# A change to a kernel

A Trainium2 kernel in raw Bass. Each change is traced through the code before it is run; then its result is given, and at the end why.

## The inputs

From the reference program:

~~~python
kernel_name = 'mk_decoder_postln_d1_seqx_r4_b64eb7'
~~~

The reference program's inputs, by name, type and shape:

~~~text
x: float32 [16, 256, 256]
ctx_1024: float32 [16, 256, 256]
L0_attn_w_qkv: float32 [768, 256]
L0_attn_w_out: float32 [256, 256]
L0_xattn_wq_w: float32 [256, 256]
L0_xattn_wq_b: float32 [256]
L0_xattn_wk_w: float32 [256, 256]
L0_xattn_wk_b: float32 [256]
L0_xattn_wv_w: float32 [256, 256]
L0_xattn_wv_b: float32 [256]
L0_ffn_router_prob: float32 [4, 512, 4]
L0_ffn_norm_w: float32 [256]
L0_ffn_norm_b: float32 [256]
L0_ffn_q_w: float32 [256, 256]
L0_ffn_q_b: float32 [256]
L0_ffn_k_w: float32 [256, 256]
L0_ffn_k_b: float32 [256]
L0_ffn_v_w: float32 [256, 256]
L0_ffn_v_b: float32 [256]
L0_ffn_o_w: float32 [256, 256]
L0_ffn_o_b: float32 [256]
~~~

## The kernel

This version passes the check below. Parts that the changes do not touch are left out, as marked.

~~~python
from contextlib import ExitStack
import concourse.bass as bass
from concourse import mybir
F32 = mybir.dt.float32
BF16 = mybir.dt.bfloat16
ALU = mybir.AluOpType
ACT = mybir.ActivationFunctionType
AX = mybir.AxisListType
NB, S, D = 16, 256, 256
P = 128
H1, D1 = 16, D // 16
H3, D3 = 8, D // 8
PREFIX = 16
EPS = 1e-5
NEG = -1.0e30
STACK_ROWS = (((0, 3, 1), (3, 5, 1), (5, 6, 1)), ((1, 6, 2), (2, 5, 2), (0, 1, 1)))
MROW = 96
NESTED = ((128, 0, 0, 128), (64, 0, 128, 192), (32, 0, 192, 256), (128, 1, 0, 64))
NESTED_OUT = ((0, 128, 0, 0, 128), (0, 64, 0, 128, 256), (0, 64, 1, 0, 64), (64, 128, 1, 0, 32))
Q3_USED = (256, 192, 128, 128, 64, 64, 64, 64)
ROWS3 = 4
T3_COLS = tuple(Q3_USED[u] + Q3_USED[ROWS3 + u] for u in range(ROWS3))
def rows3(u):
    return slice(D3 * u, D3 * u + D3)
def place3(h):
    m, u = h // ROWS3, h % ROWS3
    return u, (0 if m == 0 else Q3_USED[u])
LAG = {"P": 0, "A": 1, "B": 2, "C1": 2, "C": 3}
CONST_COLS = {}
# ... lines 30 to 34 left out
CONST_W = _at
def build(nc, xT, x, ctxT, consts, w1_qkvT, w1_oT, w2_q, w2_k, w2_vT, b2, bv2, w3_qT, w3_kT, w3_vT,
          w3_oT, b3, bv3, bo3, out):
    with ExitStack() as ctx:
        def sb(name, shape, dt=F32):
            return ctx.enter_context(nc.sbuf_tensor(name, shape, dt))
        def psum(name, shape):
            return ctx.enter_context(nc.psum_tensor(name, shape, F32))
        def sem(name):
            return ctx.enter_context(nc.semaphore(name))
        stacks1_dram = nc.dram_tensor("stacks1_dram", [2, 6, D, S], BF16, kind="Internal").ap()
# ... lines 46 to 56 left out
        CST = sb("CST", [P, CONST_W])
        ident = CST[:, CONST_COLS["ident"][0]:CONST_COLS["ident"][1]]
        identb = sb("identb", [P, P], BF16)
        MASKS = {"mask_q0": ("causal",) * 4, "mask_k0": ("bandT",) * 2}
# ... lines 61 to 65 left out
        XT = sb("XT", [P, 2, S])
        XR = sb("XR", [P, 2, D])
# ... lines 68 to 73 left out
        nmaxp1 = sb("nmaxp1", [P, 2, 32], BF16)
# ... lines 75 to 81 left out
        CT = sb("CT", [P, 2, S])
        X1T, QK2 = sb("X1T", [P, 2, S]), sb("QK2", [P, 2, S])
        V2 = sb("V2", [P, 2, D])
# ... lines 85 to 91 left out
        XN = sb("XN", [P, 2, S])
# ... lines 93 to 114 left out
        xT_in, x_in, ctxT_in = sem("xT_in"), sem("x_in"), sem("ctxT_in")
# ... lines 116 to 118 left out
        proj1, scores1, mrows1, scoresT1, pv1, attn1 = (
            sem(n) for n in ("proj1", "scores1", "mrows1", "scoresT1", "pv1", "attn1"))
        proj2, attn2 = sem("proj2"), sem("attn2")
# ... lines 122 to 125 left out
        v1_ready, v2_ready, xn_ready = sem("v1_ready"), sem("v2_ready"), sem("xn_ready")
# ... lines 127 to 133 left out
        evac1, max1, msplit1, mcopy1, norm1, ln1 = (
            sem(n) for n in ("evac1", "max1", "msplit1", "mcopy1", "norm1", "ln1"))
        rec2, max2, ln2, rows2 = sem("rec2"), sem("max2"), sem("ln2"), sem("rows2")
        rowsums2 = sem("rowsums2")
# ... lines 138 to 143 left out
        FILLS = {"A2_0": ("r1", "A", max1, N_SC1, N_SC1 - 1), "A2_1": ("r0", "A", max1, N_SC1, N_SC1),
                 "C1v": ("m1", "C", v3_plain, 1, 1),
                 "V2": ("m1", "B", v2_ready, 1, 1),
                 "X1T": ("m0", "B", act2, N_ACT2, 1), "QK2": ("m0", "B", act2, N_ACT2, 3),
                 "Pq": ("a0", "P", evac1, N_EV1, 1), "S2": ("m0", "B", act2, N_ACT2, 5),
                 "C2_0": ("r0", "C", max3, N_SC3, N_SC3), "C2_1": ("r1", "C", max3, N_SC3, N_SC3),
                 "Pk": ("a1", "P", evac1, N_EV1, 2), "PT2": ("m0", "B", pT2, 1, 1),
                 "Y2": ("m0", "B", ln2, N_LN2, 2), "mT1": ("r0", "A", mcopy1, 2, 1),
                 "mT3": ("r1", "C", mcopy3, 1, 1), "Pv": ("m1", "P", v1_ready, 1, 1),
                 "C3_0": ("r0", "C", exp3, N_T3, N_T3), "C3_1": ("r1", "C", exp3, N_T3, N_T3),
# ... lines 154 to 156 left out
        BANKS = {"m0": misc[:, 0, :], "m1": misc[:, 1, :], "r0": row_ps[:, 0, :], "r1": row_ps[:, 1, :],
                 "a0": acc[:, 0].rearrange("p i q -> p (i q)"), "a1": acc[:, 1].rearrange("p i q -> p (i q)"),
                 "c0": col_ps[:, 0, :], "c1": col_ps[:, 1, :]}
        ROW_BANKS3 = ("r0", "r1", "c0", "c1")
        COL_BANKS3 = ("c0", "c1", "r0", "r1")
        COL_BANKS1 = ("c0", "c1", "r1")
        def bank_of(fill):
            return BANKS[FILLS[fill][0]]
        def fixed(t):
            return type(t) is int
        def on(stage, t):
            return not fixed(t) or 0 <= t - LAG[stage] < NB
        def draining(t):
            return fixed(t) and t - LAG["A"] >= NB
        def first_Z(t):
            return fixed(t) and t == LAG["B"]
        def early(t):
            return fixed(t) and t == 1
        def wait(eng, s, n):
            if not fixed(n) or n > 0:
                eng.wait_ge(s, n)
        def bank_free(pe, t, fill):
            order = list(FILLS)
            n = order.index(fill)
            same = [m for m in range(len(order)) if FILLS[order[m]][0] == FILLS[fill][0]]
            if not fixed(t):
                m = same[same.index(n) - 1]
                _, stage, s, per, after = FILLS[order[m]]
                pe.wait_ge(s, (t - LAG[stage] - (0 if m < n else 1)) * per + after)
                return
            for m in same:
                _, stage, s, per, after = FILLS[order[m]]
                seq = min(t - LAG[stage] - (0 if m < n else 1), NB - 1)
                if seq >= 0:
                    pe.wait_ge(s, seq * per + after)
        def steps(eng, run):
            for t in range(4):
                run(t, t % 2)
            with eng.Fori(4, NB - 3, 2) as t:
                run(t, 0)
                run(t + 1, 1)
            for t in range(NB - 2, NB + LAG["C"]):
                run(t, t % 2)
        def wait_weights(eng, t):
            if fixed(t) and t == 1:
                eng.wait_ge(weights_in, 16 * 6)
            if fixed(t) and t == 2:
                eng.wait_ge(weights3_in, 16 * 10)
        block = ctx.enter_context(nc.Block())
        @block.sync
        def _(sp):
            n = 0
            def load(dst, src, landed):
                sp.dma_start(dst, src).then_inc(landed, 16)
            def load_weights(pairs, landed):
                for dst, src in pairs:
                    load(dst[:], src.rearrange("(k p) o -> p k o", p=P), landed)
# ... lines 214 to 221 left out
            def load_weights3():
                load_weights(((W3q, w3_qT), (W3k, w3_kT), (W3v, w3_vT), (W3o, w3_oT)), weights3_in)
                load(B3[:], b3, weights3_in)
                load(B3v[:], bv3.partition_broadcast(P), weights3_in)
                sp.wait_ge(pool_ready, 8)
                for r0, r1, tile, f0, f1 in NESTED_OUT:
                    load(B3o[r0:r1, tile, f0:f1], bo3[f0:f1].partition_broadcast(r1 - r0), weights3_in)
            def run(t, odd):
                p, a, c = (t - LAG[x] for x in ("P", "A", "C"))
                def count(n):
                    return n if fixed(n) else sp.snap(n)
                def bounce_out(i, part, ready, n, wrote):
                    first, end, step = STACK_ROWS[i][part]
                    copies = len(range(first, end, step))
                    sp.wait_ge(ready, n)
                    sp.dma_start(stacks1_dram[i, first:end:step].rearrange("s (p m) t -> p s (m t)", p=P),
                                 parts1[:, i, part:part + 1, :, :].rearrange("p s m t -> p s (m t)")
                                 .broadcast_to([P, copies, 2 * S])).then_inc(wrote, 16)
                def stack(dst, i, wrote):
                    sp.wait_ge(wrote, count(48 * p + 48))
                    sp.dma_start(dst[0:MROW].rearrange("p h t -> p (h t)"), stacks1_dram[i].rearrange(
                        "s (d h) t -> (s d) (h t)", d=D1)).then_inc(stacks1_in, 16)
                def next_input():
                    if on("A", t):
                        wait(sp, proj2, count(4 * a))
                    sp.wait_ge(proj1, count(3 * p + 3))
                    sp.dma_start(XT[:], xT[:, :, bass.ds(count(p * S + S), S)]).then_inc(xT_in, 16)
                    if on("A", t):
                        sp.dma_start(CT[:], ctxT[:, :, bass.ds(count(a * S), S)]).then_inc(ctxT_in, 16)
                if on("A", t):
                    wait(sp, ln1, count((a - 1) * N_LN1 + 2))
# ... lines 253 to 270 left out
                if fixed(t) and t + 1 >= NB and on("A", t):
                    sp.wait_ge(proj2, 4 * a)
                    sp.dma_start(CT[:], ctxT[:, :, a * S:a * S + S]).then_inc(ctxT_in, 16)
                if fixed(t) and t == 0:
                    load_weights3()
# ... lines 276 to 278 left out
            steps(sp, run)
            sp.wait_ge(out_stored, 16 * NB)
        @block.gpsimd
        def _(pool):
# ... lines 283 to 288 left out
            def select(t, g, block):
                a = t - LAG["A"]
                n = 2 * g + block
                pool.wait_ge(exp1, N_T1 * a + 3 * g + 2 + block)
                nc.gpsimd.tensor_tensor(pool_fence[:, n:n + 1], minus_half[:, 0:1], minus_half[:, 0:1], ALU.add)
                if block == 0:
                    p = PT1[:, g, 0:2, :].rearrange("p f (u w q) -> p (f u) w q", u=2, w=2)[:, :, 0, :]
                else:
                    p = PT1[:, g, 2, :].rearrange("p (u q) -> p u q", u=4)
                nc.gpsimd.affine_select(p, p, [[0, 4], [1, P]], ALU.is_ge, fill_zero, base=0,
                                        channel_multiplier=-1).then_inc(select1, 1)
            fill_zero = pool.to_reg(0.0)
            def low_part(rest, parts, mid, low, i, n):
                pool.wait_ge(mid, n)
                nc.gpsimd.tensor_tensor(parts[:, i, 2, :, :].rearrange("p m t -> p (m t)"), rest[:, i, :],
                                        parts[:, i, 1, :, :].rearrange("p m t -> p (m t)"),
                                        ALU.subtract).then_inc(low, 1)
            def root(i, ready, n, seq, norms=1):
                pool.wait_ge(ready, n)
                nc.gpsimd.tensor_tensor(rstd[:, i:i + norms, :], vare[:, i:i + norms, :],
                                        minus_half[:, 0:2 * norms].rearrange("p (n q) -> p n q", q=2), ALU.pow)\
                    .then_inc(rstd_ready[i], 1)
                pool.wait_ge(rstd_ready[i], 2 * seq + 1)
                nc.gpsimd.tensor_tensor(shift[:, i:i + norms, :], rstd[:, i:i + norms, :],
                                        nmean[:, i:i + 1, :].broadcast_to([P, norms, 2]), ALU.mult)\
                    .then_inc(rstd_ready[i], 1)
# ... lines 315 to 352 left out
        def _(act):
            def mid_part(rest, parts, evac, n, mid, i):
                act.wait_ge(evac, n)
                nc.scalar.activation(parts[:, i, 1, :, :].rearrange("p m t -> p (m t)"), rest[:, i, :],
                                     ACT.Copy).then_inc(mid, 1)
            def norm_end(i, y, dst, seq, ready, root=None):
                act.wait_ge(rstd_ready[i if root is None else root], 2 * seq + 2)
                for q in range(2):
                    nc.scalar.activation(dst[:, q, :], y[:, q, :], ACT.Identity, bias=shift[:, i, q:q + 1],
                                         scale=rstd[:, i, q:q + 1]).then_inc(ready, 1)
            def biased(dst, fill):
                for m in range(2):
                    nc.scalar.activation(dst[:, m, :], bank_of(fill)[:, m * S:m * S + S],
                                         ACT.Identity, bias=Bqk[:, m:m + 1]).then_inc(act2, 1)
            def high_part(t, i, fill):
                act.wait_ge(proj1, 3 * t + 1 + i)
                wait(act, (q_out1, k_out1)[i], 48 * t)
                nc.scalar.activation(parts1[:, i, 0, :, :].rearrange("p m t -> p (m t)"), bank_of(fill),
                                     ACT.Copy).then_inc(high1, 1)
            def copy_V1(t, odd):
                act.wait_ge(proj1, 3 * t + 3)
                if fixed(t):
                    act.wait_ge(pool_ready, 1)
                wait(act, pv1, 4 * (t - LAG["A"]))
                nc.scalar.activation(V1[:, odd].rearrange("p k h e -> p (k h) e")[:, :, 0:D1],
                                     bank_of("Pv").rearrange("p (m d) -> p m d", d=D1),
                                     ACT.Copy).then_inc(v1_ready, 1)
            def run(t, odd):
                wait_weights(act, t)
                b = t - LAG["B"]
                if on("C", t):
                    norm_end(1, Y2, X2x2, t - LAG["C"], x2_ready)
                if on("C", t):
                    act.wait_ge(proj3, 4 * (t - LAG["C"]) + 4)
                    wait(act, v3_ready, t - LAG["C"])
                    nc.scalar.activation(V3_plain[:].rearrange("p m f -> p (m f)"), bank_of("C1v"),
                                         ACT.Copy).then_inc(v3_plain, 1)
                if on("B", t):
                    norm_end(0, Y1, X1, b, x1_ready)
                    act.wait_ge(proj2, 4 * b + 1)
                    nc.scalar.activation(V2[:].rearrange("p m f -> p (m f)"), bank_of("V2"),
                                         ACT.Copy).then_inc(v2_ready, 1)
                    act.wait_ge(proj2, 4 * b + 2)
                    nc.scalar.activation(X1T[:].rearrange("p m t -> p (m t)"), bank_of("X1T"),
                                         ACT.Copy).then_inc(act2, 1)
                    act.wait_ge(rows2, 3 * b + 1)
                    for q in range(2):
                        nc.scalar.activation(unused2[:, q, :], XU2[:, q, :], ACT.Copy, accum_out=rowsum2[:, q:q + 1])\
                            .then_inc(rowsums2, 1)
                    act.wait_ge(proj2, 4 * b + 3)
                    biased(QK2, "QK2")
                if on("P", t):
                    high_part(t, 0, "Pq")
                if on("B", t):
                    act.wait_ge(max2, 4 * b + 4)
                    for q, (lo, hi) in enumerate(((0, 128), (128, 384))):
                        nc.scalar.activation(P2[:].rearrange("p c k -> p (c k)")[:, lo:hi],
                                             bank_of("S2")[:, lo:hi], ACT.Exp,
                                             bias=bias2[:, q:q + 1], scale=1.0 / 16.0,
                                             accum_out=sum2[:, q:q + 1]).then_inc(act2, 1)
                if on("P", t):
                    high_part(t, 1, "Pk")
                if on("B", t):
                    act.wait_ge(attn2, 2 * b + 1)
                    nc.scalar.activation(PT2[:].rearrange("p c k -> p (c k)"), bank_of("PT2")[:, 0:384],
                                         ACT.Copy).then_inc(pT2, 1)
                a, c = t - LAG["A"], t - LAG["C"]
                if on("P", t):
                    mid_part(rest1, parts1, evac1, N_EV1 * t + 1, mid1, 0)
                for k in range(2):
                    if on("C", t):
                        for u in range(2):
                            act.wait_ge(scoresT3, N_T3 * c + 3 * k + u + 1)
                            nc.scalar.activation(PT3[:, k, u, 0:T3_COLS[u]], col_ps[:, u, 0:T3_COLS[u]], ACT.Exp,
                                                 scale=1.0 / 16.0).then_inc(exp3, 1)
                        act.wait_ge(scoresT3, N_T3 * c + 3 * k + 3)
                        nc.scalar.activation(PT3[:, k, 2:4, 0:T3_COLS[2]], row_ps[:, :, 0:T3_COLS[2]], ACT.Exp,
                                             scale=1.0 / 16.0).then_inc(exp3, 1)
# ... lines 431 to 433 left out
                for j in range(N_T1):
                    if on("B", t) and j == (7 if first_Z(t) else 2):
                        norm_end(2, Y2, Z2, b, z2_ready, root=1)
                    if on("A", t):
                        act.wait_ge(scoresT1, N_T1 * a + j + 1)
                        if j == 0:
                            wait(act, pv1, 4 * a)
                        nc.scalar.activation(PT1[:, j // 3, j % 3, :], BANKS[COL_BANKS1[j % 3]], ACT.Exp,
                                             scale=0.25).then_inc(exp1, 1)
                if on("C1", t):
                    c1 = t - LAG["C1"]
                    for i in range(2):
                        act.wait_ge(proj3, 4 * c1 + 2 + i)
                        for m in range(2):
                            nc.scalar.activation((Q3, K3)[i][:, m, :], bank_of(("C1q", "C1k")[i])[:, m * S:m * S + S],
                                                 ACT.Identity, bias=B3[:, 2 + i, m:m + 1]).then_inc(qk3_ready, 1)
                if on("C", t):
                    wait(act, out_stored, 16 * c)
                    norm_end(3, Y3, OUT, c, out_ready)
                if fixed(t) and t == 0:
                    fold2()
            def fold2():
                act.wait_ge(folded2, 1)
                nc.scalar.activation(W2qk[:].rearrange("p m j -> p (m j)"), BANKS["m0"], ACT.Copy)\
                    .then_inc(fold_ready2, 1)
                nc.scalar.activation(Wqbk[:], BANKS["m1"][:, 0:D], ACT.Copy).then_inc(fold_ready2, 1)
                nc.scalar.activation(Bqk[:], BANKS["m1"][:, D:D + 3], ACT.Copy).then_inc(fold_ready2, 1)
            steps(act, run)
        @block.vector
        def _(dve):
# ... lines 464 to 466 left out
            def prepare_constants():
                nc.vector.tensor_copy(bk_wide[:], B2[:, 1, :].unsqueeze(2).broadcast_to([P, 2, P])).then_inc(const_ready, 1)
                nc.vector.tensor_copy(identb[:], ident).then_inc(const_ready, 1)
                for n, blocks in MASKS.items():
                    for i, block_mask in enumerate(blocks):
                        nc.vector.tensor_copy(masks[n][:, i * P:i * P + P], cst(block_mask)).then_inc(const_ready, 1)
                dve.wait_ge(low1, 2)
                for i in range(2):
                    nc.vector.tensor_copy(K1[MROW:P, i, :, :], cst("pick1", MROW, P).unsqueeze(2).broadcast_to([32, H1, S]))\
                        .then_inc(const_ready, 1)
                nc.vector.tensor_copy(pick3[:], cst("pick3").unsqueeze(2).broadcast_to([P, H3, P]))\
                    .then_inc(const_ready, 1)
            def norm_stats(i, y, s):
                for q in range(2):
                    nc.vector.bn_stats(stats[:, i, q, :], y[:, q, :]).then_inc(s, 1)
            def norm_aggregate(i, s, n):
                dve.wait_ge(s, n + 2)
                nc.vector.memset(fence[:, N_SC1 + i:N_SC1 + i + 1], 0.0)
                for q in range(2):
                    nc.vector.bn_aggr(mv[:, i, q, :], stats[:, i, q, :]).then_inc(s, 1)
            def norm_moments(i, s, n):
                dve.wait_ge(s, n + 4)
                nc.vector.tensor_scalar(vare[:, i, :], mv[:, i, :, 1], EPS, None, ALU.add).then_inc(s, 1)
                nc.vector.tensor_scalar(nmean[:, i, :], mv[:, i, :, 0], -1.0, None, ALU.mult).then_inc(s, 1)
            def norm_moments_twice(i, s, n):
                dve.wait_ge(s, n + 4)
                var = mv[:, i, :, 1]
                nc.vector.tensor_scalar(vare[:, i, :], var, EPS, 0.25, ALU.add, ALU.mult).then_inc(s, 1)
                nc.vector.tensor_scalar(vare[:, i + 1, :], var, 1.0 + EPS, EPS * EPS, ALU.mult, ALU.add).then_inc(s, 1)
                nc.vector.tensor_scalar(nmean[:, i, :], mv[:, i, :, 0], -1.0, None, ALU.mult).then_inc(s, 1)
            def norm(i, y, s, base, n):
                norm_stats(i, y, s)
                norm_aggregate(i, s, base + n)
                norm_moments(i, s, base + n)
            def split_max(nmax, nmaxp, heads, maxes, n_max, split, base):
                dve.wait_ge(maxes, n_max)
                nc.vector.tensor_copy(nmaxp[:, :, 0:heads], nmax[:]).then_inc(split, 1)
                dve.wait_ge(split, base + 1)
                nc.vector.tensor_tensor(nmaxp[:, :, heads:2 * heads], nmax[:], nmaxp[:, :, 0:heads],
                                        ALU.subtract).then_inc(split, 1)
            def maxima3_first(c, us):
                for u in us:
                    dve.wait_ge(scores3, N_SC3 * c + u + 1)
                    nc.vector.tensor_reduce(nmax3[:, 0].rearrange("p (m u) -> p m u", m=2)[:, :, u],
                                            BANKS[ROW_BANKS3[u]].rearrange("p (m k) -> p m k", m=2),
                                            AX.X, ALU.max, negate=True).then_inc(max3, 1)
            def maxima3_last(c):
                dve.wait_ge(scores3, N_SC3 * c + N_SC3)
                nc.vector.tensor_reduce(nmax3[:, 1, 0:2], row_ps[:, :, 0:S], AX.X, ALU.max, negate=True)\
                    .then_inc(max3, 1)
            def split_max3(c):
                each = nmax3[:].unsqueeze(2).broadcast_to([P, 2, ROWS3, H3])
                dve.wait_ge(max3, N_SC3 * c + N_SC3)
                nc.vector.tensor_copy(nmaxp3[:, :, :, 0:H3], each).then_inc(msplit3, 1)
                dve.wait_ge(msplit3, 2 * c + 1)
                nc.vector.tensor_tensor(nmaxp3[:, :, :, H3:2 * H3], each, nmaxp3[:, :, :, 0:H3],
                                        ALU.subtract).then_inc(msplit3, 1)
            def copy_max3(c):
                dve.wait_ge(mrows3, c + 1)
                nc.vector.tensor_copy(mrow3[:], bank_of("mT3").bitcast(BF16)[:, 0:S]).then_inc(mcopy3, 1)
            def copy_max(mrow, fill, ready, n, copied):
                dve.wait_ge(ready, n)
                nc.vector.tensor_copy(mrow[MROW:P, :], bank_of(fill)[MROW:P, :].bitcast(BF16)[:, 0:S])\
                    .then_inc(copied, 1)
            def spread_max(mrow, dst, heads, copied, n):
                dve.wait_ge(copied, n)
                nc.vector.tensor_copy(dst, mrow[MROW:P, :].unsqueeze(1).broadcast_to([32, heads, S]))\
                    .then_inc(copied, 1)
            def row_maxima(j, heads, dst, scores, n, done):
                dve.wait_ge(scores, n)
                nc.vector.tensor_reduce(dst, row_ps[:, (j + 1) % 2, :].rearrange("p (h k) -> p h k", h=heads),
                                        AX.X, ALU.max, negate=True).then_inc(done, 1)
            def masked_maxima(j, nmax, scores, n):
                dve.wait_ge(scores, n)
                nc.vector.memset(fence[:, j:j + 1], 0.0)
                for u in range(2):
                    h = 2 * (j - 4) + u
                    last = nc.vector.tensor_tensor_reduce(
                        unused[:, h, :], row_ps[:, (j + 1) % 2, u * S:u * S + S], mask_last[:], -1.0, 3.0e38,
                        ALU.add, ALU.min, nmax[:, 1, h:h + 1])
                last.then_inc(max1, 1)
            def rest1_of(t, i, fill):
                dve.wait_ge(high1, 2 * t + i + 1)
                nc.vector.tensor_tensor(rest1[:, i, :], bank_of(fill), parts1[:, i, 0, :, :].rearrange(
                    "p m t -> p (m t)"), ALU.subtract).then_inc(evac1, 1)
            def divide1(a, half):
# ... lines 553 to 565 left out
            def divide3(c):
                dve.wait_ge(pv3, c + 1)
                for half, n in ((0, 0), (1, 6)):
                    places = [x for x in NESTED if x[1] == half]
                    for rows, k, t0, t1 in places:
                        nc.vector.reciprocal(rsum3[0:rows, k, t0:t1], acc[0:rows, k, 1, t0:t1]).then_inc(norm3, 1)
                    dve.wait_ge(norm3, 8 * c + n + len(places))
                    for rows, k, t0, t1 in places:
                        nc.vector.tensor_tensor(OT3[0:rows, k, t0:t1], acc[0:rows, k, 0, t0:t1],
                                                rsum3[0:rows, k, t0:t1], ALU.mult).then_inc(norm3, 1)
            def norm_XN(c1):
                dve.wait_ge(proj3, 4 * c1 + 1)
                for rows, k, t0, t1 in NESTED:
                    nc.vector.tensor_scalar(XN[0:rows, k, t0:t1], bank_of("Z")[0:rows, k * S + t0:k * S + t1],
                                            B3[0:rows, 0, k:k + 1], B3[0:rows, 1, k:k + 1],
                                            ALU.mult, ALU.add).then_inc(xn_ready, 1)
            def maxima2(b):
                dve.wait_ge(proj2, 4 * b + 4)
                for q, (lo, hi) in enumerate(((0, 128), (128, 384))):
                    nc.vector.tensor_reduce(nmax2[:, q:q + 1], bank_of("S2")[:, lo:hi], AX.X, ALU.max,
                                            negate=True).then_inc(max2, 1)
                dve.wait_ge(max2, 4 * b + 2)
                dve.wait_ge(rows2, 3 * b + 3)
                nc.vector.tensor_tensor(nmaxr2[:], nmax2[:], row2[:], ALU.subtract).then_inc(max2, 1)
                dve.wait_ge(max2, 4 * b + 3)
                nc.vector.scalar_tensor_tensor(out=bias2[:], in0=nmaxr2[:], scalar=1.0 / 16.0, in1=row2_16[:],
                                               op0=ALU.mult, op1=ALU.add).then_inc(max2, 1)
            def run(t, odd):
                wait_weights(dve, t)
                if fixed(t) and t == 1:
                    dve.wait_ge(pool_ready, 8)
                    prepare_constants()
# ... lines 598 to 600 left out
                for j in range(N_SC1):
# ... lines 602 to 605 left out
                    if on("B", t) and j == 0:
                        dve.wait_ge(attn1, b + 1)
                        dve.wait_ge(x_in, 16 * b + 16)
                        for q in range(2):
                            nc.vector.tensor_tensor(Y1[:, q, :], bank_of("A4")[:, q * D:q * D + D], XR[:, q, :],
                                                    ALU.add).then_inc(ln1, 1)
                        dve.wait_ge(ln1, N_LN1 * b + 2)
                        norm_stats(0, Y1, ln1)
                    if on("B", t) and j == 1:
                        norm_aggregate(0, ln1, N_LN1 * b + 2)
                    if on("B", t) and j == 2:
                        norm_moments(0, ln1, N_LN1 * b + 2)
                if on("A", t):
                    split_max(nmax1, nmaxp1, H1, max1, N_SC1 * a + N_SC1, msplit1, 2 * a)
                if on("C", t):
                    maxima3_first(c, (0, 1))
                if on("B", t) and draining(t):
                    maxima2(b)
                if on("C", t):
                    maxima3_first(c, (2, 3))
                if on("B", t) and not draining(t):
                    maxima2(b)
                if on("C", t):
                    maxima3_last(c)
                    split_max3(c)
                if on("P", t) and not early(t):
                    rest1_of(t, 0, "Pq")
                if on("C", t):
                    copy_max3(c)
                if on("A", t):
                    copy_max(mrow1, "mT1", mrows1, a + 1, mcopy1)
                if on("P", t) and not early(t):
                    rest1_of(t, 1, "Pk")
                if on("A", t):
                    spread_max(mrow1, Q1[MROW:P, 1 - odd, :, :], H1, mcopy1, 2 * a + 1)
                if on("B", t):
# ... lines 642 to 648 left out
                    for q in range(2):
                        nc.vector.scalar_tensor_tensor(out=Y2[:, q, :], in0=bank_of("Y2")[:, q * D:q * D + D],
                                                       scalar=rsum2[:, q:q + 1], in1=X1b[:, q, :],
                                                       op0=ALU.mult, op1=ALU.add).then_inc(ln2, 1)
# ... lines 653 to 655 left out
                    norm_moments_twice(1, ln2, N_LN2 * b + 2)
                if on("C1", t) and draining(t):
                    norm_XN(c1)
                if on("C", t):
                    divide3(c)
                if on("C1", t) and not draining(t):
                    norm_XN(c1)
                if on("C", t):
# ... lines 664 to 676 left out
        def _(pe):
            mm = nc.tensor.matmul
            def tokens_by_feature(fill, w, xt, i, cols=S):
                m, k = i // 2, i % 2
                n = S if k == 0 else cols
                return mm(bank_of(fill)[:, m * S:m * S + n], w[:, k, m * P:m * P + P], xt[:, k, 0:n],
                          start=(k == 0), stop=(k == 1), skip_group_check=True)
            def features_by_token(fill, w, xt, q, parts=range(2)):
                for k in parts:
                    last = mm(bank_of(fill)[:, q * D:q * D + D], xt[:, k, q * P:q * P + P], w[:, k, 0:D],
                              start=(k == 0), stop=(k == 1))
                return last
            def turn(fill, src):
                for k in range(2):
                    for q in range(2):
                        last = nc.tensor.transpose(bank_of(fill)[:, k * S + q * P:k * S + q * P + P],
                                                   src[:, q, k * P:k * P + P], ident)
                return last
            def project(t, fill, ready, n, w, xt, i, done):
                if i == 0:
                    pe.wait_ge(ready, n)
                    bank_free(pe, t, fill)
                last = tokens_by_feature(fill, w, xt, i)
                if i == 3:
                    last.then_inc(done, 1)
            def Z(t):
                c = t - LAG["C1"]
                pe.wait_ge(z2_ready, 2 * c + 2)
                bank_free(pe, t, "Z")
                turn("Z", Z2).then_inc(proj3, 1)
            def C1_qk(t, fill, w):
                c = t - LAG["C1"]
                pe.wait_ge(xn_ready, 4 * c + 4)
                bank_free(pe, t, fill)
                for i in range(4):
                    last = tokens_by_feature(fill, w, XN, i, P)
                last.then_inc(proj3, 1)
            def C1_v(t):
                bank_free(pe, t, "C1v")
                bank = bank_of("C1v")
                mm(bank[:, 0:D], XN[:, 0, 0:P], W3v[:, 0, :], start=True, stop=False)
                mm(bank[:, 0:D], XN[:, 1, 0:P], W3v[:, 1, :], start=False, stop=True)
                mm(bank[:, D:2 * D], XN[:, 0, P:S], W3v[:, 0, :], start=True, stop=True).then_inc(proj3, 1)
            def A2_scores(t, j, q1, k1):
# ... lines 721 to 739 left out
                last.then_inc(scores1, 1)
            def keep_busy(n, bank):
                for _ in range(n):
                    mm(BANKS[bank], idle_work[:, 0:P], idle_work[:], start=True, stop=True)
            def C2_first(t):
# ... lines 745 to 748 left out
                if fixed(t):
                    wait(pe, exp1, N_T1 * (min(t - LAG["A"], NB)))
                else:
                    pe.wait_ge(exp1, N_T1 * (t - LAG["A"]))
                for m in range(2):
# ... lines 754 to 758 left out
            def C2_last(t):
                c = t - LAG["C"]
                pe.wait_ge(max3, N_SC3 * c + 2)
                for u in range(2):
                    last = mm(row_ps[:, u, 0:S], Q3[rows3(u), 0, P:S], K3[rows3(u), 0, :], start=True, stop=True)
                last.then_inc(scores3, 1)
            def turn_max(t, stage, fill, split, nmaxp, ready):
                bank_free(pe, t, fill)
                pe.wait_ge(split, 2 * (t - LAG[stage]) + 2)
                rows = bank_of(fill)[MROW:P, :].bitcast(BF16)
                for q in range(2):
                    last = nc.tensor.transpose(rows[:, q * P:q * P + P], nmaxp[:, q, :], identb[:])
                last.then_inc(ready, 1)
            def turn_max3(t):
                bank_free(pe, t, "mT3")
                pe.wait_ge(msplit3, 2 * (t - LAG["C"]) + 2)
                rows = bank_of("mT3").bitcast(BF16)
                for q in range(2):
                    last = nc.tensor.transpose(rows[:, q * P:q * P + P],
                                               nmaxp3[:, q].rearrange("p u e -> p (u e)"), identb[:])
                last.then_inc(mrows3, 1)
            def turn_X1(t):
                pe.wait_ge(x1_ready, 2 * (t - LAG["B"]) + 2)
                bank_free(pe, t, "X1T")
                turn("X1T", X1).then_inc(proj2, 1)
            def S2(t):
                pe.wait_ge(act2, N_ACT2 * (t - LAG["B"]) + 3)
                bank_free(pe, t, "S2")
                bank = bank_of("S2")
                mm(bank[:, 0:P], identb[:], masks["mask_q0"][:, 0:P], start=True, stop=False)
                for k in range(2):
                    mm(bank[:, 0:P], QK2[:, k, 0:P], CT[:, k, 0:P], start=False, stop=(k == 1))
                mm(bank[:, S:S + P], identb[:], masks["mask_q0"][:, 0:P], start=True, stop=False,
                   skip_group_check=True)
                for k in range(2):
                    last = mm(bank[:, P:P + S], QK2[:, k, P:S], CT[:, k, :], start=False, stop=(k == 1),
                              skip_group_check=True)
                last.then_inc(proj2, 1)
            def V2_projection(t, i):
                if i == 0:
                    pe.wait_ge(ctxT_in, 16 * (t - LAG["B"]) + 16)
                    bank_free(pe, t, "V2")
                last = features_by_token("V2", W2v, CT, i // 2, (i % 2,))
                if i == 3:
                    last.then_inc(proj2, 1)
            def turn_P2(t):
                pe.wait_ge(act2, N_ACT2 * (t - LAG["B"]) + 5)
                bank_free(pe, t, "PT2")
                for i in range(3):
                    last = nc.tensor.transpose(bank_of("PT2")[:, i * P:i * P + P], P2[:, i, :], ident)
                last.then_inc(attn2, 1)
            def Y2_product(t):
                b = t - LAG["B"]
                pe.wait_ge(pT2, b + 1)
                pe.wait_ge(v2_ready, b + 1)
                bank_free(pe, t, "Y2")
                bank = bank_of("Y2")
                mm(bank[:, 0:D], PT2[:, 0, :], V2[:, 0, :], start=True, stop=True)
                mm(bank[:, D:2 * D], PT2[:, 1, :], V2[:, 0, :], start=True, stop=False)
                mm(bank[:, D:2 * D], PT2[:, 2, :], V2[:, 1, :], start=False, stop=True).then_inc(attn2, 1)
            def C3_scores(t, k):
                c = t - LAG["C"]
                if k == 0:
                    pe.wait_ge(mcopy3, c + 1)
                    bank_free(pe, t, "C3_0")
                    bank_free(pe, t, "C3_1")
                else:
                    pe.wait_ge(exp3, N_T3 * c + 3)
                keys = slice(k * P, k * P + P)
                heads = [(h, *place3(h)) for h in range(H3)]
                for h, u, col in heads:
                    mm(BANKS[COL_BANKS3[u]][:, col:col + Q3_USED[h]], K3[rows3(u), h // ROWS3, keys],
                       Q3[rows3(u), h // ROWS3, 0:Q3_USED[h]], start=(h < ROWS3), stop=False, skip_group_check=True)
                for h, u, col in heads:
                    last = mm(BANKS[COL_BANKS3[u]][:, col:col + Q3_USED[h]], pick3[rows3(u), h, :],
                              mrow3[rows3(u), 0:Q3_USED[h]], start=False, stop=(h >= ROWS3), skip_group_check=True)
                    if h >= ROWS3 and u != 2:
                        last.then_inc(scoresT3, 1)
            def C3_products(t, k):
                c = t - LAG["C"]
                if k == 0:
                    pe.wait_ge(v3_ready, c + 1)
                    if fixed(t):
                        pe.wait_ge(evac1, N_EV1 * min(t + 1, NB))
                        pe.wait_ge(norm1, N_NORM1 * min(t - LAG["A"], NB))
                        wait(pe, norm3, 8 * c)
                    else:
# ... lines 846 to 886 left out
            def A3_products(t, g, v1):
# ... lines 888 to 891 left out
                if g == 0:
                    pe.wait_ge(v1_ready, a + 1)
                    if fixed(t):
                        wait(pe, norm1, N_NORM1 * a)
                        pe.wait_ge(evac1, N_EV1 * min(t + 1, NB))
                if even and (not fixed(t) or t >= LAG["C"]):
                    pe.wait_ge(norm3, 8 * (t - LAG["C"]) + (6 if g == 0 else 8))
                pe.wait_ge(select1, N_SEL1 * a + 2 * g + 1)
                for u in range(4):
# ... lines 901 to 908 left out
            def P_v(t, i):
                if i == 0:
                    if fixed(t) and t == 0:
                        pe.wait_ge(w1v_in, 16)
                    bank_free(pe, t, "Pv")
                last = features_by_token("Pv", W1[:, :, 2 * D:3 * D], XT, i // 2, (i % 2,))
                if i == 3:
                    last.then_inc(proj1, 1)
            def A4(t, half):
                pe.wait_ge(norm1, N_NORM1 * (t - LAG[("A", "B")[half]]) + (4, 8)[half])
                if half == 0:
                    bank_free(pe, t, "A4")
                for q in range(2):
                    last = mm(bank_of("A4")[:, q * D:q * D + D], OT1[:, half, q * P:q * P + P], W1o[:, half, :],
                              start=(half == 0 and q == 0), stop=(half == 1), skip_group_check=True)
                if half == 1:
                    last.then_inc(attn1, 1)
            def C4(t):
                pe.wait_ge(norm3, 8 * (t - LAG["C"]) + 8)
                bank_free(pe, t, "C4")
                bank = bank_of("C4")
                mm(bank[:, 0:D], OT3[:, 0, 0:P], W3o[:, 0, :], start=True, stop=False)
                mm(bank[:, 0:D], OT3[:, 1, 0:P], W3o[:, 1, :], start=False, stop=True)
                mm(bank[:, D:D + P], OT3[:, 0, P:S], W3o[:, 0, 0:P], start=True, stop=True).then_inc(attn3, 1)
# ... lines 933 to 949 left out
            def run(t, odd):
                b = t - LAG["B"]
                q1, k1, v1 = Q1[:, 1 - odd], K1[:, 1 - odd], V1[:, 1 - odd]
                def Pq(i, first=False):
                    if on("P", t) and early(t) == first:
                        project(t, "Pq", xT_in, 16 * t + 16, W1[:, :, 0:D], XT, i, proj1)
                def Pk(i, first=False):
                    if on("P", t) and early(t) == first:
                        project(t, "Pk", xT_in, 16 * t + 16, W1[:, :, D:2 * D], XT, i, proj1)
                def Pv(i, first=False):
                    if on("P", t) and early(t) == first:
                        P_v(t, i)
                last_one, second_last = fixed(t) and t == NB + LAG["C"] - 1, fixed(t) and t == NB + LAG["C"] - 2
                if early(t):
                    pe.wait_ge(fold_ready2, 3)
                    keep_busy(6, "c1")
                    for projection in (Pq, Pk, Pv):
                        for i in range(4):
# ... lines 968 to 971 left out
                def Q2_(i):
                    if on("B", t):
                        project(t, "QK2", act2, N_ACT2 * b + 1, W2qk, X1T, i, proj2)
                def scores(g, f):
                    if on("A", t):
                        A3_scores(t, g, f, q1, k1)
                def products(g):
                    if on("A", t):
                        A3_products(t, g, v1)
                for j in range(N_SC1):
                    if on("A", t):
                        A2_scores(t, j, q1, k1)
                    if j == 0 and on("B", t):
                        A4(t, 1)
                    if j == 1 and on("C", t) and not last_one:
                        C1_v(t)
                    if j == 2:
                        Pq(0)
                    if 3 <= j <= 6 and on("B", t):
                        V2_projection(t, j - 3)
                    if j == 7 and on("B", t):
                        turn_X1(t)
                    if j in (8, 9):
                        Pq(j - 7)
                    if j == 9:
                        Pq(3)
                    if j >= 10:
                        Q2_(2 * j - 20)
                        Q2_(2 * j - 19)
                Pk(0)
                if on("C", t):
# ... lines 1003 to 1008 left out
                if last_one:
                    pe.wait_ge(ln3, N_LN3 * (NB - 2) + 4)
                    keep_busy(3, "m0")
                if on("C", t):
                    C2_last(t)
                Pk(2)
                Pk(3)
                Pv(0)
                Pv(1)
                if second_last:
                    pe.wait_ge(v2_ready, NB)
                    keep_busy(4, "m1")
                if on("B", t):
                    turn_P2(t)
                if early(t):
                    keep_busy(4, "c1")
                if on("A", t):
                    turn_max(t, "A", "mT1", msplit1, nmaxp1, mrows1)
                if last_one:
                    keep_busy(5, "m0")
                if on("C", t):
                    turn_max3(t)
                Pv(2)
                Pv(3)
                if last_one:
                    keep_busy(2, "m0")
                if on("B", t) and draining(t):
                    Y2_product(t)
                if on("C", t):
                    C3_scores(t, 0)
                if on("B", t) and not draining(t):
                    Y2_product(t)
                if last_one:
                    keep_busy(3, "m0")
                if second_last:
                    keep_busy(3, "m1")
                if early(t):
                    keep_busy(5, "c1")
                if on("C", t):
                    C3_scores(t, 1)
                    C3_products(t, 0)
                scores(0, 0)
                scores(0, 1)
                if on("C1", t) and draining(t):
                    Z(t)
                if on("C", t):
                    C3_products(t, 1)
                scores(0, 2)
                if on("C1", t) and draining(t):
                    C1_qk(t, "C1q", W3q)
                    C1_qk(t, "C1k", W3k)
                scores(1, 0)
                scores(1, 1)
                if on("C1", t) and not draining(t) and not first_Z(t):
                    Z(t)
                scores(1, 2)
# ... lines 1065 to 1072 left out
                if last_one:
                    keep_busy(10, "m0")
                if on("C", t):
                    C4(t)
# ... lines 1077 to 1092 left out
def layer_constants():
    import numpy as np
    c = np.zeros((P, CONST_W), np.float32)
    def put(name, a, rows=slice(None)):
        c[rows, CONST_COLS[name][0]:CONST_COLS[name][1]] = a
# ... lines 1098 to 1104 left out
    for name, heads in (("pick1", H1), ("pick3", H3)):
# ... lines 1106 to 1108 left out
        put(name, np.tile(pick, (P // 32, 1)))
    return c
def kernel(**inputs):
# ... lines 1112 to 1116 left out
    def by_feature(a):
        return a.reshape(NB * S, 2, P).transpose(2, 1, 0)
    def by_token(a):
        return a.reshape(NB * 2, P, D).transpose(1, 0, 2)
    def halves(*vs):
        return np.stack([v.reshape(2, P) for v in vs]).transpose(2, 0, 1)
# ... lines 1123 to 1138 left out
    args = [nc.dram_tensor(f"in_{k}", v.shape, mybir.dt.from_np(v.dtype), kind="ExternalInput").ap()
            for k, v in arrays.items()]
    out = nc.dram_tensor("out", (P, NB * 2, D), F32, kind="ExternalOutput").ap()
# ... lines 1142 to 1146 left out
~~~

## The check

Each version is built for the chip and then run in the instruction-level simulator with its race detector on. The run must end, and the outputs must be finite and agree with the reference within bounds. A version can fail by a data race, a semaphore race, a deadlock, NaN or inf, wrong values, a read of memory that it has not written, or a refusal by the build. The simulator fills memory that was never written with NaN and refuses most reads of bytes that still belong to an earlier tile. The race detector takes semaphore waits and drains, with what follows from them, as order. Queue order serves between TensorE's matmuls and transposes, except in the row-tile case below; on another engine it does not order a compute instruction's write after an earlier compute instruction's read, whatever the distance. It also counts as data races, when nothing orders them, two engines on one PSUM bank and 32-partition quadrant, reads included; two matmuls from different row tiles of one tiling mode into one bank and quadrant; and two Pool instructions in which different Q7 cores both read or both write the same 16 partitions, the cores being counted from each operand's start partition. A wait on an engine's compute instruction covers its earlier compute instructions. Most reads of SBUF or PSUM bytes last written under another tensor's name are refused, padding included.

## Change 1, to the kernel above

~~~diff
--- before.py
+++ after.py
@@ -168,6 +168,8 @@
             return not fixed(t) or 0 <= t - LAG[stage] < NB
         def draining(t):
             return fixed(t) and t - LAG["A"] >= NB
+        def without_P(t):
+            return fixed(t) and t == NB
         def first_Z(t):
             return fixed(t) and t == LAG["B"]
         def early(t):
@@ -369,6 +371,10 @@
                 wait(act, (q_out1, k_out1)[i], 48 * t)
                 nc.scalar.activation(parts1[:, i, 0, :, :].rearrange("p m t -> p (m t)"), bank_of(fill),
                                      ACT.Copy).then_inc(high1, 1)
+            def copy_V2(n):
+                act.wait_ge(proj2, n)
+                nc.scalar.activation(V2[:].rearrange("p m f -> p (m f)"), bank_of("V2"),
+                                     ACT.Copy).then_inc(v2_ready, 1)
             def copy_V1(t, odd):
                 act.wait_ge(proj1, 3 * t + 3)
                 if fixed(t):
@@ -389,17 +395,16 @@
                                          ACT.Copy).then_inc(v3_plain, 1)
                 if on("B", t):
                     norm_end(0, Y1, X1, b, x1_ready)
-                    act.wait_ge(proj2, 4 * b + 1)
-                    nc.scalar.activation(V2[:].rearrange("p m f -> p (m f)"), bank_of("V2"),
-                                         ACT.Copy).then_inc(v2_ready, 1)
-                    act.wait_ge(proj2, 4 * b + 2)
+                    if not without_P(t):
+                        copy_V2(4 * b + 1)
+                    act.wait_ge(proj2, 4 * b + (1 if without_P(t) else 2))
                     nc.scalar.activation(X1T[:].rearrange("p m t -> p (m t)"), bank_of("X1T"),
                                          ACT.Copy).then_inc(act2, 1)
                     act.wait_ge(rows2, 3 * b + 1)
                     for q in range(2):
                         nc.scalar.activation(unused2[:, q, :], XU2[:, q, :], ACT.Copy, accum_out=rowsum2[:, q:q + 1])\
                             .then_inc(rowsums2, 1)
-                    act.wait_ge(proj2, 4 * b + 3)
+                    act.wait_ge(proj2, 4 * b + (2 if without_P(t) else 3))
                     biased(QK2, "QK2")
                 if on("P", t):
                     high_part(t, 0, "Pq")
@@ -410,6 +415,8 @@
                                              bank_of("S2")[:, lo:hi], ACT.Exp,
                                              bias=bias2[:, q:q + 1], scale=1.0 / 16.0,
                                              accum_out=sum2[:, q:q + 1]).then_inc(act2, 1)
+                if without_P(t):
+                    copy_V2(4 * b + 4)
                 if on("P", t):
                     high_part(t, 1, "Pk")
                 if on("B", t):
@@ -579,8 +586,8 @@
                     nc.vector.tensor_scalar(XN[0:rows, k, t0:t1], bank_of("Z")[0:rows, k * S + t0:k * S + t1],
                                             B3[0:rows, 0, k:k + 1], B3[0:rows, 1, k:k + 1],
                                             ALU.mult, ALU.add).then_inc(xn_ready, 1)
-            def maxima2(b):
-                dve.wait_ge(proj2, 4 * b + 4)
+            def maxima2(t, b):
+                dve.wait_ge(proj2, 4 * b + (3 if without_P(t) else 4))
                 for q, (lo, hi) in enumerate(((0, 128), (128, 384))):
                     nc.vector.tensor_reduce(nmax2[:, q:q + 1], bank_of("S2")[:, lo:hi], AX.X, ALU.max,
                                             negate=True).then_inc(max2, 1)
@@ -619,12 +626,12 @@
                     split_max(nmax1, nmaxp1, H1, max1, N_SC1 * a + N_SC1, msplit1, 2 * a)
                 if on("C", t):
                     maxima3_first(c, (0, 1))
-                if on("B", t) and draining(t):
-                    maxima2(b)
+                if on("B", t) and (draining(t) or without_P(t)):
+                    maxima2(t, b)
                 if on("C", t):
                     maxima3_first(c, (2, 3))
-                if on("B", t) and not draining(t):
-                    maxima2(b)
+                if on("B", t) and not draining(t) and not without_P(t):
+                    maxima2(t, b)
                 if on("C", t):
                     maxima3_last(c)
                     split_max3(c)
@@ -987,7 +994,7 @@
                         C1_v(t)
                     if j == 2:
                         Pq(0)
-                    if 3 <= j <= 6 and on("B", t):
+                    if 3 <= j <= 6 and on("B", t) and not without_P(t):
                         V2_projection(t, j - 3)
                     if j == 7 and on("B", t):
                         turn_X1(t)
@@ -1018,15 +1025,21 @@
                 if second_last:
                     pe.wait_ge(v2_ready, NB)
                     keep_busy(4, "m1")
+                if without_P(t):
+                    for i in range(4):
+                        V2_projection(t, i)
+                    turn_max(t, "A", "mT1", msplit1, nmaxp1, mrows1)
+                    turn_max3(t)
+                    C3_scores(t, 0)
                 if on("B", t):
                     turn_P2(t)
                 if early(t):
                     keep_busy(4, "c1")
-                if on("A", t):
+                if on("A", t) and not without_P(t):
                     turn_max(t, "A", "mT1", msplit1, nmaxp1, mrows1)
                 if last_one:
                     keep_busy(5, "m0")
-                if on("C", t):
+                if on("C", t) and not without_P(t):
                     turn_max3(t)
                 Pv(2)
                 Pv(3)
@@ -1034,8 +1047,10 @@
                     keep_busy(2, "m0")
                 if on("B", t) and draining(t):
                     Y2_product(t)
-                if on("C", t):
+                if on("C", t) and not without_P(t):
                     C3_scores(t, 0)
+                if without_P(t):
+                    keep_busy(3, "a0")
                 if on("B", t) and not draining(t):
                     Y2_product(t)
                 if last_one:
~~~

### Trace

1. The hunks, in order.
 - `without_P(t)`: new predicate, true only for fixed t == NB = 16.
 - `copy_V2(n)`: ACT helper, waits `proj2` n, reads m1, writes V2, increments `v2_ready`.
 - ACT B part: at t = 16 the V2 copy is skipped there, X1T waits 4b+1, and QK2 waits 4b+2.
 - ACT after the S2 exponentials: `copy_V2(4 * b + 4)` at t = 16.
 - DVE `maxima2(t, b)`: waits `proj2` 4b+3 at t = 16.
 - DVE order: at t = 16, maxima2 moves between the two `maxima3_first` calls.
 - PE j loop: no V2_projection at j = 3..6 when t = 16.
 - PE later: at t = 16, V2_projection, turn_max, turn_max3 and C3_scores(0) come before turn_P2; their old calls are skipped.
 - PE: `keep_busy(3, "a0")` before Y2_product, writing PSUM bank a0.

2. Values at t = 16. Stage P is off (16 - 0 is not below NB). a = 15, b = 14, c = 13, c1 = 14. `draining(16)` is false because 15 < 16. `steps` reaches 16 in its final Python range 14..18, so it is fixed.

3. Count of `proj2`. Before t = 16, b = 13 ends at 56. Old order: V2 57, X1T 58, QK2 59, S2 60. New order: turn_X1 57, QK2 58, S2 59, V2 60. ACT waits 57 for X1T, 58 for QK2 and 60 for V2; DVE waits 59 for S2. All match. SP at t = 16 runs `sp.wait_ge(proj2, 4*a)` = 60 before overwriting CT, and 60 is now V2, the last CT reader on the PE queue. No early overwrite. At t = 17 the count resumes at 61 with V2 first, as its waits expect.

4. Deadlock among the moved calls? V2_projection needs `v3_plain` ≥ 14 (ACT copies C1v of c = 13, filled at j = 1), `v1_ready` ≥ 16 (from t = 15), and `v2_ready` ≥ 14. turn_max needs msplit1 = 32 and `max3` complete for c = 13. DVE reaches `maxima3_last` after maxima2, which needs S2 and `rows2`. The producers of `rows2` are left out; the same DVE order runs at t = 17. C3_scores(0) needs `mcopy3` 14 and, through bank_free on r0, `mcopy1` 31. DVE issues copy_max3 and copy_max before anything that waits for turn_P2 in the printed lines. ACT waits `attn2` before the exp3 work, and C3_scores(0) needs no new exp3. No printed cycle appears.

5. Bank m1 and buffer V2. Would the later V2 fill overlap a read of C1v? bank_free includes `v3_plain`, so it does not. The V2 buffer was last read by Y2_product of b = 13 at t = 15, before PE increment 60, so copy_V2 is ordered. Y2_product at t = 16 waits `v2_ready` 15, which ACT gives after the exponentials without needing Y2.

6. Bank a0 under keep_busy. Readers before it: ACT's high_part and DVE's rest1_of(15), covered by PE's `evac1` wait N_EV1*16 at t = 15 (rest1_of waits for `high1` first); divide3(12), covered by C4's wait on norm3 8*12+8; divide1(14), covered by A4(16, 1), which waits N_NORM1*14+8. The writes that follow are PE's own, on the same queue. No printed reader is left unordered.

7. Which waits left with the removed block? The skipped V2_projection at j = 3 held two waits for i == 0: `pe.wait_ge(ctxT_in, 16 * (t - LAG["B"]) + 16)` and bank_free. Here the first is `ctxT_in` ≥ 240, and it guards CT for a = 14. Who else on PE reads CT? S2 does: `mm(bank[:, 0:P], QK2[:, k, 0:P], CT[:, k, 0:P], ...)` and `CT[:, k, :]`. Its own waits are `act2` ≥ N_ACT2*14+3 and bank_free "S2". Neither names `ctxT_in`. Until now S2 leaned on the V2_projection wait earlier on the same queue.

8. Is S2 really before the moved V2_projection at t = 16? The S2 call is in a left-out part of `run`. The printed lines fix the order still: ACT runs `copy_V2` (wait 60) only after the exponentials of S2, DVE's maxima2 waits 59 for S2, and the new block sits directly before turn_P2. Between C2_last and that block no S2 call is printed, nor is there one inside it or before turn_P2, which waits on act2 5 from S2's exponentials. A call after turn_P2 would deadlock at the other steps, where maxima2 waits 4b+4, so S2 precedes the new block.

9. Does anything else order the CT load before S2(16)? The load for a = 14 is issued by SP at t = 15: `sp.wait_ge(proj2, 4*a)` = 56, then `sp.dma_start(CT[:], ctxT[...]).then_inc(ctxT_in, 16)`. The 56th increment is S2(15), so the DMA writes CT some time after it. Its completion shows in `ctxT_in`. PE last waited `ctxT_in` ≥ 224 at t = 15, which is the previous load. The act2 chain runs X1T, QK2, from X1, Y1, attn1 and `x_in`; none of these printed waits names ctxT_in. Later DMAs from SP completing, such as an XR load, prove nothing about it: the Trainium skill's DMA page states that completion is not FIFO per issuing engine and only the full semaphore count shows that data landed. A hidden `ctxT_in` wait would have to sit in left-out lines; nothing printed suggests a second one, since CT is read only in S2 and V2_projection.

10. Consequence. In time the load probably lands long before S2(16), because most of t = 15 and the start of t = 16 lie between, so values would likely be right. The race detector, however, counts for this pair only waits and what follows from them. The SP DMA write of CT and the PE read in S2 at t = 16 have no such path. At t = 17 V2_projection stands first again, so only t = 16 is exposed.

11. Weighing. The semaphore counts, the banks and the queue orders hold in the printed lines. The lost ordering of the CT load before S2(16) is present on every schedule. The forecast is a data race on CT between the DMA and the tensor engine; the remaining doubt is a hidden wait.

Verdict before the run: it fails with a data race (chance of passing: 7 in 100).

### Result

The version failed with a data race.

~~~text
RaceCondition: Single-core race (core 0)
READ(CT) without proper synchronization with prior op WRITE(CT) that updates ctxT_in to 240, but this READ only waited on ctxT_in >= 224. The prior op is SDMA packets on HWDGE queue of SP (qSPDynamicHW) engines 0,1,2,3,4,5,6,7,8,9,10,11,12,13,14,15 (#204 on engine 0).
Prior Instruction I-358 :  SP DMACopy wait:S[proj2]>=56 out=[dt.float32@CT_set:[[512, 128], [256, 2], [1, 256]]] in=[dt.float32@in_ctxT_set+3584:[[4096, 256], [1, 1], [1, 256]]] queue=qSPDynamicHW mode=Copy oob_is_err=True cce_op=AluOpType.bypass single_packet=False ant_dge_precooked=False  update:S[ctxT_in]+=16
Current Instruction I-7139 :  PE Matmult out=[dt.float32@misc_set:[[1024, 128], [1, 128]]] in=[dt.float32@CT_set:[[512, 128], [1, 128]], dt.float32@QK2_set:[[512, 128], [1, 128]]] start_tensor_calc=False stop_tensor_calc=False tile_size=(128, 128) tile_position=(0, 0) 
~~~

## Trying a fix

Steps 7 to 10 found this fault: SP's DMA I-358 writes CT and raises `ctxT_in` to 240, while PE matmul I-7139, S2's read of CT with QK2, had waited only for 224. S2 at t = 16 needs its own wait for 240; the moved V2_projection's wait comes too late.

~~~diff
--- before.py
+++ after.py
@@ -790,4 +790,6 @@
                 turn("X1T", X1).then_inc(proj2, 1)
             def S2(t):
+                if without_P(t):
+                    pe.wait_ge(ctxT_in, 16 * (t - LAG["B"]) + 16)
                 pe.wait_ge(act2, N_ACT2 * (t - LAG["B"]) + 3)
                 bank_free(pe, t, "S2")
~~~

At t = 16 the new wait is for 16 * 14 + 16 = 240, the full completion of the load before both CT products in S2. That load needs only `proj2` 56, so no printed cycle arises. The next CT load waits for `proj2` 60, after this wait, so its increment is ordered. The moved block keeps its place. The remaining risk is a hidden second fault among the moved bank writes or in left-out lines; a pass is likely. Chance of passing: 88 in 100.

The patched version passed the check.

The run confirms that the wait for 240 at the head of S2 orders the CT load before both products, and that no second fault hid behind the race in the simulator; the patched version was not run on a chip. The patch cures the fault and keeps every move of the change. It gives up only the freedom of S2 at t = 16 to start before the load has landed. The try rests on step 8's placing of the S2 call, which is not printed. The message supports that placing: the read had waited only for 224, so it came before the moved V2_projection's wait for 240. The try's words that the load "needs only `proj2` 56" are too strong. SP must also get past its earlier waits, such as the one on `ln1` at t = 15 and any in the left-out lines; the pass shows that none of them closes a cycle with the new wait.

## Why change 1 failed

The deciding rule, from the DMA page of the Trainium skill, is that only the full semaphore count shows the data landed. In the passing kernel S2 had no `ctxT_in` wait of its own either; the V2_projection ahead of it on the tensor engine's queue waited for the same load and so protected it. A chip is exposed too, since nothing there holds S2 back from stale or half-written CT. Much of t = 15 and t = 16 lies between, so actual bad data is unlikely (not run).

The trace in hindsight. Step 7 decided it by asking which wait left with the moved block, and step 9 followed the load; the conclusions of both hold. Step 9 goes too far in saying that the load's completion shows only in `ctxT_in`, and that the completion of later DMAs from SP proves nothing about the load. Each engine's increment is a strongly ordered write that lands after every earlier write from that engine. The full count of a later DMA that runs on all the engines of the load would therefore show that the load had landed; that of a DMA on fewer engines would not. The reported race shows that no such order reached S2. Step 8 rested on a left-out S2 call, placed by inference from the waits of `copy_V2` and maxima2. Step 6 leaned on divide1's unseen body, and step 4 on the unseen producers of `rows2`. The result settles the doubt about a hidden `ctxT_in` wait for 240 ahead of S2: there was none. The pass of the patched version settles for the simulator that the moved calls neither deadlock nor race on m1 or a0. Step 10's view that the load probably lands in time was not tested.

To carry over. When a block is moved later on a queue, list the DMA waits it carried and check that every other reader of the same buffer that now comes first is still ordered after the load's full semaphore count, by its own wait or by another path.
